# A change to a kernel

A Trainium2 kernel in Tile for eight cores. Each change is traced through the code before it is run; then its result is given, and at the end why.

## The inputs

From the reference program:

~~~python
kernel_name = 'mk_seq_postln_d1_jaxref_r8_b71119'
~~~

The reference program's inputs, by name, type and shape, before any split over the cores:

~~~text
L0_attn_x: bfloat16 [4, 512, 128]
L0_attn_Wq: bfloat16 [128, 128]
L0_attn_Wk: bfloat16 [128, 128]
L0_attn_Wv: bfloat16 [128, 128]
L0_attn_Wg: bfloat16 [128, 128]
L0_attn_Wgk1: bfloat16 [128, 16]
L0_attn_Wgk2: bfloat16 [16, 128]
L0_attn_bgk2: bfloat16 [128]
L0_attn_gamma: bfloat16 [128]
L0_attn_beta: bfloat16 [128]
L0_attn_Wout: bfloat16 [128, 128]
L0_ffn_w1_w: bfloat16 [512, 128]
L0_ffn_w1_s: bfloat16 [512]
L0_ffn_w2_w: bfloat16 [512, 128]
L0_ffn_w2_s: bfloat16 [512]
L0_ffn_h1_w: bfloat16 [512, 512]
L0_ffn_h1_s: bfloat16 [512]
L0_ffn_h2_w: bfloat16 [512, 512]
L0_ffn_h2_s: bfloat16 [512]
L0_ffn_w3_w: bfloat16 [128, 512]
L0_ffn_w3_s: bfloat16 [128]
~~~

## The kernel

This version passes the check below.

~~~python
import ml_dtypes
import numpy as np
import concourse.bass as bass
from concourse import masks, mybir
from concourse.libnrt import CoreAddress, get_dma_mask_from_physical
from concourse.replica_groups import logical_to_physical_core_id
BF = mybir.dt.bfloat16
F32 = mybir.dt.float32
ACTF = mybir.ActivationFunctionType
ALU = mybir.AluOpType
GROUP = [list(range(8))]
def input_shard_spec():
    four = ("core_a", "core_b")
    spec = {"L0_attn_x": (four, None, None)}
    for w in ("w1", "w2"):
        spec["L0_ffn_%s_w" % w] = (four, None)
        spec["L0_ffn_%s_s" % w] = (four,)
    for w in ("h1", "h2"):
        spec["L0_ffn_%s_w" % w] = (four, "hbm")
        spec["L0_ffn_%s_s" % w] = (four,)
    spec["L0_ffn_w3_w"] = (None, four)
    return spec
def _constants():
    p = np.arange(128)
    head = p // 8
    eye = np.eye(128, dtype=np.float32)
    same = (head[:, None] == head[None, :]).astype(np.float32)
    later = (p[:, None] > p[None, :]).astype(np.float32)
    cols = dict(later=later, later_eye=later + eye, same=same, center=eye - 1.0 / 128, half=eye / 2, minus_half=-eye / 2)
    offsets, parts, at = {}, [], 0
    for name, a in cols.items():
        offsets[name] = (at, at + a.shape[1])
        at += a.shape[1]
        parts.append(a)
    table = np.concatenate(parts, axis=1).astype(ml_dtypes.bfloat16)
    masks = np.concatenate([np.zeros_like(same), same], axis=0).astype(ml_dtypes.bfloat16)
    return offsets, table, masks
def kernel(tc, ins, outs):
    nc = tc.nc
    out = outs[0][:]
    I = {k.replace("L0_", ""): v[:] for k, v in ins.items()}
    offsets, table_np, masks_np = _constants()
    first = float(ml_dtypes.bfloat16(0.996 * (128e-5) ** 0.5))
    second = float(ml_dtypes.bfloat16((128e-5 - first ** 2) ** 0.5))
    eps_parts = (first / 128, second / 128)
    table_d = nc.inline_tensor(table_np, name="const_table")
    masks_d = nc.inline_tensor(masks_np, name="const_masks")
    from contextlib import ExitStack
    ENG = mybir.EngineType
    with ExitStack() as ctx:
        sb = ctx.enter_context(tc.sbuf_pool(name="sb", bufs=1))
        ps = ctx.enter_context(tc.psum_pool(name="ps", bufs=1))
        def T(shape, dt=BF, name=None):
            return sb.tile(shape, dt, name=name)
        def bank(n, shape, dt=F32, name=None):
            return ps.tile(shape, dt, name=name, tag="bank%d" % n, bufs=1)
        pe, act, dve, pool, sp_ = nc.tensor, nc.scalar, nc.vector, nc.gpsimd, nc.sync
        WCOLS = 7 * 128
        H1, H2, W1, W2, W3 = 0, 256, 512, 640, 768
        every = T([128, 8, WCOLS], name="every")
        rest = [T([64, 8, 256], BF, name="rest%d" % h) for h in range(2)]
        sched = ctx.enter_context(ExitStack())
        sched.enter_context(tc.manual_schedule(engines={ENG.PE, ENG.DVE, ENG.Activation, ENG.Pool, ENG.SP}))
        pe_half = pe.snap(pe.partition_id() % 2)
        xt = T([128, 2, 2, 128], name="xt")
        tab = T([128, table_np.shape[1]], name="tab")
        mask = T([128, 128], name="mask")
        wgk1 = T([128, 128], name="wgk1")
        wgk2 = T([128, 128], name="wgk2")
        bmat = T([128, 128], name="bmat")
        wk, wq, wv, wg, wo = (T([128, 128], name=n) for n in ("wk", "wq", "wv", "wg", "wo"))
        wsh = T([128, WCOLS], name="wsh")
        srow = T([128, WCOLS], name="srow")
        gbt = T([128, 2], name="gbt")
        s3c = T([128, 1], name="s3c")
        zero = T([128, 512], BF, name="zero")
        dve.memset(wgk2[:], 0.0)
        dve.memset(wgk1[:], 0.0)
        dve.memset(zero[:], 0.0)
        dve.memset(bmat[:], 0.0)
        eye_t = T([128, 128], name="eye_t")
        pool.dma_start(out=wgk2[0:16, :], in_=I["attn_Wgk2"])
        pool.dma_start(out=bmat[0:1, :], in_=I["attn_bgk2"].unsqueeze(0))
        masks.make_identity(nc, eye_t[:])
        eye = eye_t[:]
        def row(src, at, times):
            r = src.unsqueeze(0).unsqueeze(1).to_broadcast((128, times, 128))
            return dict(out=srow[:, at:at + times * 128].rearrange("p (t c) -> p t c", t=times), in_=r)
        act.preload_act_table_set("natural_log_exp_and_others")
        act.dma_start(out=wgk1[:, 0:16], in_=I["attn_Wgk1"])
        sp_.dma_start(out=xt[:], in_=I["attn_x"][0].rearrange("(h p b) j -> p h b j", h=2, p=128, b=2))
        sp_.dma_start(out=wk[:], in_=I["attn_Wk"])
        sp_.dma_start(out=wv[:], in_=I["attn_Wv"])
        pool.dma_start(out=wq[:], in_=I["attn_Wq"])
        sp_.dma_start(out=wsh[:, H1:H1 + 256], in_=I["ffn_h1_w"])
        sp_.dma_start(out=wsh[:, H2:H2 + 256], in_=I["ffn_h2_w"])
        act.dma_start(**row(I["ffn_h1_s"], H1, 2))
        act.dma_start(**row(I["ffn_h2_s"], H2, 2))
        sp_.dma_start(out=wsh[:, W1:W1 + 128], in_=I["ffn_w1_w"])
        sp_.dma_start(out=wsh[:, W2:W2 + 128], in_=I["ffn_w2_w"])
        sp_.dma_start(out=wsh[:, W3:W3 + 128], in_=I["ffn_w3_w"])
        sp_.dma_start(out=s3c[:], in_=I["ffn_w3_s"].unsqueeze(1))
        sp_.dma_start(out=tab[:], in_=table_d[:, :])
        sp_.dma_start(out=wg[:], in_=I["attn_Wg"])
        sp_.dma_start(**row(I["ffn_w1_s"], W1, 1))
        sp_.dma_start(**row(I["ffn_w2_s"], W2, 1))
        sp_.dma_start(out=wo[:], in_=I["attn_Wout"])
        sp_.dma_start(out=gbt[:, 0:1], in_=I["attn_gamma"].unsqueeze(1))
        sp_.dma_start(out=gbt[:, 1:2], in_=I["attn_beta"].unsqueeze(1))
        def const(name):
            a, b = offsets[name]
            return tab[:, a:b]
        nones = T([128, 256], name="nones")
        meanc = T([128, 1], name="meanc")
        eps = T([128, 1], F32, name="eps")
        xo = T([128, 260], name="xo")
        xp_ = T([128, 256], name="xp_")
        gate = T([128, 257], F32, name="gate")
        cum = T([128, 257], F32, name="cum")
        dve.memset(nones[:], -1.0)
        dve.memset(meanc[:], 1.0 / 128)
        dve.memset(eps[:], 1e-5)
        nhalf = T([128, 2], F32, name="nhalf")
        epsc = T([128, 2], name="epsc")
        for n in range(2):
            dve.memset(epsc[:, n:n + 1], eps_parts[n])
        dve.memset(nhalf[:], -0.5)
        dve.memset(xo[:, 256:260], 0.0)
        dve.memset(gate[:, 256:257], 0.0)
        dve.memset(cum[:, 0:1], 1.0)
        for h in range(2):
            dve.memset(rest[h][:, 1:8, :], 0.0)
        warm = bank(7, [128, 512], F32, "warm")
        def heat(n, cols=512):
            for _ in range(n):
                pe.matmul(warm[:, 0:cols], zero[:, 0:128], zero[:, 0:cols], start=True, stop=True)
        heat(1)
        heat(1, 256)
        H = [slice(0, 128), slice(128, 256)]
        xo_ps = bank(4, [128, 256], BF, "xo_ps")
        for b in range(2):
            src = xt[:, bass.ds(pe_half, 1), 1 - b, :].rearrange("p o j -> p (o j)")
            pe.transpose(xo_ps[:, H[b]], src, eye)
        w1T_ps = bank(5, [128, 128], BF, "w1T_ps")
        pe.transpose(w1T_ps[:], wgk1[:], eye)
        xp_ps = bank(6, [128, 256], BF, "xp_ps")
        for b in range(2):
            pe.transpose(xp_ps[:, H[b]], xt[:, 0, 1 - b, :], eye)
        heat(1, 256)
        dve.tensor_copy(xo[:, 0:256], xo_ps[:])
        wgk1T = T([128, 128], name="wgk1T")
        act.mul(wgk1T[:], w1T_ps[:], -1.0)
        act.copy(xp_[:], xp_ps[:])
        own = xo[:, 0:256]
        own_e = xo[:, 128:256]
        own_o = xo[:, 0:128]
        own_shift = xo[:, 0:258].rearrange("p (s c) -> p s c", s=2)[:, :, 0:128]
        prev = [xp_[:, h] for h in H]
        wrepk = T([128, 8, 128], name="wrepk")
        wrepq = T([128, 8, 128], name="wrepq")
        for w, wr in ((wk, wrepk), (wq, wrepq)):
            pool.tensor_copy(
                wr[:].rearrange("i k (h v) -> i k h v", v=8),
                w[:].rearrange("i (h k) -> i k h", k=8).unsqueeze(3).to_broadcast((128, 8, 16, 8)),
            )
        pid = pool.partition_id()
        pool.dma_start(out=mask[:], in_=masks_d[bass.ds((pid % 2) * 128, 128), :])
        w12_ps = bank(5, [128, 128], F32, "w12_ps")
        pe.matmul(w12_ps[:], wgk1T[:], wgk2[:], start=True, stop=True)
        w12 = T([128, 128], name="w12")
        dve.tensor_copy(w12[:], w12_ps[:])
        w12r = T([128, 128], name="w12r")
        dve.tensor_tensor(w12r[:], w12_ps[:], w12[:], ALU.subtract)
        y_ps = bank(3, [128, 256], F32, "y_ps")
        pe.matmul(y_ps[:], bmat[:], nones[:], start=True, stop=False)
        v_ps = bank(4, [128, 256], F32, "v_ps")
        pe.matmul(v_ps[:], wv[:], own, start=True, stop=True)
        pe.matmul(y_ps[:], w12[:], own, start=False, stop=False)
        pe.matmul(y_ps[:], w12r[:], own, start=False, stop=True)
        vv = T([128, 2, 128], name="vv")
        act.copy(vv[:].rearrange("p b t -> p (b t)"), v_ps[:])
        krO, krE = [], []
        def krep(lst, at, cols, name):
            t = bank(at, [128, 4, 128], F32, name)
            g = len(lst)
            for n in range(4):
                pe.matmul(t[:, n, :], wrepk[:, 4 * g + n, :], cols, start=True, stop=True)
            lst.append(t)
        kv_o = T([128, 8, 128], name="kv_o")
        kv_e = T([128, 8, 128], name="kv_e")
        vge = T([128, 128], name="vge")
        def kvmul(dst, src, g, v):
            dve.tensor_tensor(dst[:, 4 * g:4 * g + 4], src[g][:], v.unsqueeze(1).to_broadcast((128, 4, 128)), ALU.mult)
        krep(krO, 0, own_o, "krO")
        yp_ps = bank(5, [128, 2, 128], F32, "yp_ps")
        for b in range(2):
            pe.matmul(yp_ps[:, b, :], nones[:, 0:128], bmat[:], start=True, stop=False)
            pe.matmul(yp_ps[:, b, :], prev[b], w12[:], start=False, stop=False)
            pe.matmul(yp_ps[:, b, :], prev[b], w12r[:], start=False, stop=True)
        ypf = yp_ps[:].rearrange("p b c -> p (b c)")
        krep(krO, 1, own_o, "krO")
        krep(krE, 2, own_e, "krE")
        a_own = T([128, 256], F32, name="a_own")
        e_own = T([128, 256], F32, name="e_own")
        l_own = T([128, 256], F32, name="l_own")
        sp = T([128, 256], F32, name="sp")
        for h in H:
            act.activation(a_own[:, h], y_ps[:, h], ACTF.Abs)
        for h in H:
            act.activation(e_own[:, h], a_own[:, h], ACTF.Exp, scale=-1.0)
        for h in H:
            act.activation(l_own[:, h], e_own[:, h], ACTF.Ln, bias=1.0)
        kvmul(kv_o, krO, 0, vv[:, 0, :])
        for h in H:
            dve.scalar_tensor_tensor(sp[:, h], y_ps[:, h], 0.0, l_own[:, h], ALU.max, ALU.add)
        a_prev = T([128, 256], F32, name="a_prev")
        e_prev = T([128, 256], F32, name="e_prev")
        l_prev = T([128, 256], BF, name="l_prev")
        r_prev = T([128, 256], BF, name="r_prev")
        act.activation(a_prev[:], ypf, ACTF.Abs)
        act.activation(gate[:, H[0]], sp[:, H[0]], ACTF.Exp, scale=-1.0 / 16)
        act.activation(gate[:, H[1]], sp[:, H[1]], ACTF.Exp, scale=-1.0 / 16)
        kvmul(kv_o, krO, 1, vv[:, 0, :])
        dve.tensor_tensor(vge[:], vv[:, 1, :], gate[:, 0:128], ALU.mult)
        pair = T([128, 128], F32, name="pair")
        dve.tensor_tensor(pair[:], gate[:, 0:128], gate[:, 128:256], ALU.mult)
        qr = T([128, 8, 2, 128], name="qr")
        qp = {}
        def qrep(g):
            qp[g] = bank(g % 2, [128, 2, 2, 128], F32, "qp")
            for n in range(2):
                pe.matmul(qp[g][:, n], wrepq[:, 2 * g + n, :], own_shift, start=True, stop=True)
        def qcopy(g):
            act.copy(qr[:, 2 * g:2 * g + 2].rearrange("p k b t -> p (k b t)"), qp[g][:].rearrange("p k b t -> p (k b t)"))
        def qgate(g):
            pool.tensor_tensor(
                qr[:, 2 * g:2 * g + 2, 1, :], qr[:, 2 * g:2 * g + 2, 1, :],
                gate[:, 129:257].unsqueeze(1).to_broadcast((128, 2, 128)), ALU.mult,
            )
        wog = T([128, 128], name="wog")
        wob = T([128, 128], name="wob")
        gbf = T([128, 2], F32, name="gbf")
        wt_ps = bank(4, [128, WCOLS], BF, "wt_ps")
        mine = T([128, WCOLS], name="mine")
        qrep(0)
        krep(krE, 3, own_e, "krE")
        qrep(1)
        u_ps = []
        def ustart(g):
            u_ps.append(bank((6, 2)[g], [128, 4, 128], F32, "u_ps"))
            pe.matmul(u_ps[g][:], eye, kv_o[:, 4 * g:4 * g + 4], start=True, stop=False)
        def uend(g):
            pe.matmul(u_ps[g][:], eye, kv_e[:, 4 * g:4 * g + 4], start=False, stop=True)
        ustart(0)
        for n in range(6):
            pe.transpose(wt_ps[:, n * 128:(n + 1) * 128], wsh[:, n * 128:(n + 1) * 128], eye)
        qcopy(0)
        act.activation(e_prev[:], a_prev[:], ACTF.Exp, scale=-1.0)
        act.activation(r_prev[:], ypf, ACTF.Relu)
        act.activation(l_prev[:], e_prev[:], ACTF.Ln, bias=1.0)
        qcopy(1)
        qgate(0)
        s3f = T([128, 1], F32, name="s3f")
        s3_eye = T([128, 128], name="s3_eye")
        s3_mean = T([128, 128], name="s3_mean")
        pool.tensor_copy(s3f[:], s3c[:])
        pool.tensor_scalar(s3_eye[:], eye, s3f[:], None, ALU.mult)
        pool.tensor_scalar(s3_mean[:], nones[:, 0:128], s3f[:], 1.0 / 128, ALU.mult, ALU.mult)
        pool.tensor_copy(gbf[:], gbt[:])
        qgate(1)
        kvmul(kv_e, krE, 0, vge[:])
        kvmul(kv_e, krE, 1, vge[:])
        kvp_ps = bank(7, [128, 2, 2, 128], F32, "kvp_ps")
        for b in range(2):
            pe.matmul(kvp_ps[:, 0, b, :], prev[b], wk[:], start=True, stop=True)
            pe.matmul(kvp_ps[:, 1, b, :], prev[b], wv[:], start=True, stop=True)
        qrep(2)
        uend(0)
        w3_ps = bank(3, [128, 128], F32, "w3_ps")
        dl_ps = bank(5, [128, 2, 128], F32, "dl_ps")
        for b, first in ((0, "later"), (1, "later_eye")):
            for n, part in enumerate((r_prev, l_prev)):
                pe.matmul(dl_ps[:, b, :], const(first), part[:, 0:128], start=n == 0, stop=False)
                pe.matmul(dl_ps[:, b, :], const("later"), part[:, 128:256], start=False, stop=n == 1)
        ustart(1)
        uend(1)
        pe.matmul(w3_ps[:], wsh[:, W3:W3 + 128], s3_eye[:], start=True, stop=False)
        pe.matmul(w3_ps[:], wsh[:, W3:W3 + 128], s3_mean[:], start=False, stop=True)
        qrep(3)
        decay = T([128, 256], F32, name="decay")
        qcopy(2)
        act.activation(decay[:], dl_ps[:].rearrange("p b c -> p (b c)"), ACTF.Exp, scale=-1.0 / 16)
        kprev = T([128, 2, 128], name="kprev")
        act.copy(kprev[:].rearrange("p b c -> p (b c)"), kvp_ps[:, 0].rearrange("p b c -> p (b c)"))
        act.copy(mine[:, W3:W3 + 128], w3_ps[:])
        qcopy(3)
        qgate(2)
        send = ctx.enter_context(ExitStack())
        cc = send.enter_context(tc.collective(replica_groups=GROUP, shared_outs=[every[:]], sems=1))
        qgate(3)
        S = T([128, 8, 128], name="S")
        prod = T([128, 8, 2, 128], name="prod")
        def scan(k):
            dve.tensor_tensor_scan(S[:, k, :], pair[:], u_ps[k // 4][:, k % 4, :], 0.0, ALU.mult, ALU.add)
        def prods(k, n):
            dve.tensor_tensor(
                prod[:, k:k + n], S[:, k:k + n].unsqueeze(2).to_broadcast((128, n, 2, 128)), qr[:, k:k + n], ALU.mult,
            )
        o_ps = bank(7, [128, 260], F32, "o_ps")
        o_shift = o_ps[:, 0:258].rearrange("p (s c) -> p s c", s=2)[:, :, 0:128]
        def sums(k, n, last=False):
            for kk in range(k, k + n):
                pe.matmul(o_shift, const("center"), prod[:, kk], start=False, stop=last and kk == k + n - 1)
        for k in range(3):
            scan(k)
        vhat = T([128, 2, 128], name="vhat")
        dve.tensor_tensor(vhat[:].rearrange("p b c -> p (b c)"), kvp_ps[:, 1].rearrange("p b c -> p (b c)"), decay[:], ALU.mult)
        scan(3)
        dve.tensor_tensor(mine[:, 0:W3], wt_ps[:, 0:W3], srow[:, 0:W3], ALU.mult)
        g_ps = bank(5, [128, 256], F32, "g_ps")
        pe.matmul(g_ps[:], wg[:], own, start=True, stop=True)
        a_g = T([128, 256], BF, name="a_g")
        g_sb = T([128, 256], BF, name="g_sb")
        e_g = T([128, 256], F32, name="e_g")
        l_g = T([128, 256], BF, name="l_g")
        sig = T([128, 256], F32, name="sig")
        sg = T([128, 256], BF, name="sg")
        st_ps = bank(0, [128, 128], F32, "st_ps")
        for b in range(2):
            pe.matmul(st_ps[:], kprev[:, b, :], vhat[:, b, :], start=b == 0, stop=b == 1)
        q_ps = bank(1, [128, 3, 128], F32, "q_ps")
        pe.matmul(q_ps[:, 0:2, :], wq[:], own, start=True, stop=True)
        pe.matmul(q_ps[:, 2, :], wk[:], own_e, start=True, stop=True)
        woT_ps = bank(4, [128, 128], BF, "woT_ps")
        pe.transpose(woT_ps[:], wo[:], eye)
        qq = T([128, 3, 128], name="qq")
        woT = T([128, 128], name="woT")
        rr = T([128, 256], name="rr")
        a0 = T([128, 128], name="a0")
        act.copy(g_sb[:], g_ps[:])
        act.copy(qq[:], q_ps[:])
        act.activation(a_g[:], g_sb[:], ACTF.Abs)
        act.copy(woT[:], woT_ps[:])
        act.activation(e_g[:], a_g[:], ACTF.Exp, scale=-1.0)
        st_bd = T([128, 128], BF, name="st_bd")
        dve.tensor_tensor(st_bd[:], st_ps[:], mask[:], ALU.mult)
        prods(0, 4)
        dve.tensor_tensor_scan(cum[:, 1:129], pair[:], zero[:, 0:128], 1.0, ALU.mult, ALU.add)
        scan(4)
        scan(5)
        scan(6)
        prods(4, 2)
        scan(7)
        prods(6, 1)
        prods(7, 1)
        pe.matmul(o_ps[:], eye, zero[:, 0:260], start=True, stop=False)
        r_ps = bank(3, [128, 256], F32, "r_ps")
        pe.matmul(r_ps[:], st_bd[:], qq[:, 0:2, :].rearrange("p b t -> p (b t)"), start=True, stop=True)
        qk = T([128, 128], name="qk")
        pool.tensor_tensor(qk[:], qq[:, 2, :], qq[:, 1, :], ALU.mult)
        (recv,) = cc.sems
        inc = cc.remote_dma_broadcast_einops(every[:], mine[:], remote_sem=recv, repeat="R p f -> S p R f")
        cc.wait_inc(recv, inc, acquire=[every[:]])
        send.close()
        pool.tensor_tensor(cum[:, 129:257], gate[:, 128:256], cum[:, 0:128], ALU.mult)
        sums(0, 4)
        a0_ps = bank(0, [128, 128], F32, "a0_ps")
        pe.matmul(a0_ps[:], const("same"), qk[:], start=True, stop=True)
        woc_ps = bank(4, [128, 128], F32, "woc_ps")
        pe.matmul(woc_ps[:], woT[:], const("center"), start=True, stop=True)
        act.copy(rr[:], r_ps[:])
        act.activation(l_g[:], e_g[:], ACTF.Ln, bias=1.0)
        act.copy(a0[:], a0_ps[:])
        act.activation(wob[:], woc_ps[:], ACTF.Copy, scale=gbf[:, 1:2])
        sg_ps = bank(5, [128, 256], F32, "sg_ps")
        pe.matmul(sg_ps[:], const("half"), a_g[:], start=True, stop=False)
        pe.matmul(sg_ps[:], const("minus_half"), g_sb[:], start=False, stop=False)
        pe.matmul(sg_ps[:], eye, l_g[:], start=False, stop=True)
        act.activation(sig[:], sg_ps[:], ACTF.Exp, scale=-1.0)
        act.activation(wog[:], woc_ps[:], ACTF.Copy, scale=gbf[:, 0:1])
        cr = T([128, 256], name="cr")
        dv = T([128, 128], name="dv")
        pool.tensor_tensor(cr[:], rr[:], cum[:, 1:257], ALU.mult)
        pool.tensor_tensor(dv[:], a0[:], vv[:, 1, :], ALU.mult)
        pool.tensor_tensor(sg[:], g_sb[:], sig[:], ALU.mult)
        sums(4, 2)
        xc_ps = bank(6, [128, 2, 128], F32, "xc_ps")
        pe.matmul(o_ps[:, 0:256], const("center"), cr[:], start=False, stop=False)
        sums(6, 1)
        pe.matmul(o_ps[:, 128:256], const("center"), dv[:], start=False, stop=False)
        sums(7, 1, True)
        junk = bank(2, [128, 512], F32, "junk")
        def keep_warm(n, cols=512):
            for _ in range(n):
                pe.matmul(junk[:, 0:cols], zero[:, 0:128], zero[:, 0:cols], start=True, stop=True)
        xres = T([128, 2, 128], F32, name="xres")
        for b in range(2):
            pe.matmul(xc_ps[:, b, :], xo[:, H[b]], const("center"), start=True, stop=False)
            pe.matmul(xc_ps[:, b, :], sg[:, H[b]], wob[:], start=False, stop=True)
        sq = T([128, 256], BF, name="sq")
        act.activation(sq[:], o_ps[:, 0:256], ACTF.Square)
        m = T([128, 256], BF, name="m")
        dve.tensor_tensor(m[:], o_ps[:, 0:256], sg[:], ALU.mult)
        dve.tensor_copy(xres[:].rearrange("p b j -> p (b j)"), xc_ps[:].rearrange("p b j -> p (b j)"))
        var_ps = bank(0, [128, 2], F32, "var_ps")
        a_ps = bank(1, [128, 2, 128], F32, "a_ps")
        for b in range(2):
            pe.matmul(var_ps[:, b:b + 1], sq[:, H[b]], meanc[:], start=True, stop=True)
        for b in range(2):
            pe.matmul(a_ps[:, b, :], m[:, H[b]], wog[:], start=True, stop=True)
        lnv = T([128, 2], F32, name="lnv")
        rstd = T([128, 2], F32, name="rstd")
        act.activation(lnv[:], var_ps[:], ACTF.Ln, bias=eps[:])
        act.activation(rstd[:], lnv[:], ACTF.Exp, scale=-0.5)
        xp = T([128, 2, 128], BF, name="xp")
        xsq = T([128, 2, 128], F32, name="xsq")
        ss1 = T([128, 2], F32, name="ss1")
        ln1 = T([128, 2], F32, name="ln1")
        rs1 = T([128, 2], F32, name="rs1")
        for b in range(2):
            dve.scalar_tensor_tensor(xp[:, b, :], a_ps[:, b, :], rstd[:, b:b + 1], xres[:, b, :], ALU.mult, ALU.add)
        for b in range(2):
            act.activation(xsq[:, b, :], xp[:, b, :], ACTF.Square, scale=128.0 ** -0.5, accum_out=ss1[:, b:b + 1])
        act.activation(ln1[:], ss1[:], ACTF.Ln, bias=eps[:])
        act.activation(rs1[:], ln1[:], ACTF.Exp, scale=-0.5)
        act.preload_act_table_set("silu_and_others")
        x1 = T([128, 2, 128], BF, name="x1")
        x1T_ps = [bank(n, [128, 128], BF, "x1T_ps") for n in (5, 7)]
        x1T = T([128, 256], BF, name="x1T")
        keep_warm(6)
        for b in range(2):
            dve.tensor_scalar(x1[:, b, :], xp[:, b, :], rs1[:, b:b + 1], None, ALU.mult)
            pe.transpose(x1T_ps[b][:], x1[:, b, :], eye)
        for b in range(2):
            dve.tensor_copy(
                x1T[:].rearrange("j (h b p) -> j h b p", h=2, b=2)[:, :, 1 - b, :], x1T_ps[b][:].rearrange("j (h p) -> j h p", h=2),
            )
        def wslot(rank, at):
            return every[:, rank, at:at + 128]
        hid = [[T([128, 4, 128], name="hid%d%d" % (n, b)) for b in range(2)] for n in range(3)]
        th = T([128, 2, 4, 128], name="th")
        at1 = [[(0, 2), (3, 4)], [(5, 7), (1, 6)]]
        for b in range(2):
            for q in range(2):
                p1 = bank(at1[b][q][0], [128, 2, 128], F32, "p1")
                p2 = bank(at1[b][q][1], [128, 2, 128], F32, "p2")
                for w, p, at in ((0, p1, W1), (1, p2, W2)):
                    for n in range(2):
                        pe.matmul(p[:, n, :], wslot(2 * (2 * q + n) + w, at), x1T[:, H[b]], start=True, stop=True)
                act.activation(th[:, b, 2 * q:2 * q + 2, :], p1[:], ACTF.Silu)
                dve.tensor_tensor(hid[0][b][:, 2 * q:2 * q + 2, :], th[:, b, 2 * q:2 * q + 2, :], p2[:], ALU.mult)
        act.preload_act_table_set("gelu_and_others")
        at2 = {(1, 0): (0, 3), (1, 1): (5, 1), (2, 0): (2, 4), (2, 1): (7, 6)}
        def layer(n, b, at):
            for q in range(2):
                acc = bank(at2[n, b][q], [128, 2, 128], F32, "acc%d%d" % (n, b))
                for o in range(2):
                    ob = 2 * q + o
                    for ib in range(4):
                        pe.matmul(acc[:, o, :], wslot(2 * ob + ib // 2, at + 128 * (ib % 2)), hid[n - 1][b][:, ib, :], start=ib == 0, stop=ib == 3)
                act.activation(hid[n][b][:, 2 * q:2 * q + 2, :], acc[:], ACTF.Gelu)
        layer(1, 0, H1)
        layer(1, 1, H1)
        layer(2, 0, H2)
        layer(2, 1, H2)
        cc = send.enter_context(tc.collective(replica_groups=GROUP, shared_outs=[r[:] for r in rest], sems=2))
        ysq = T([128, 130], F32, name="ysq")
        ss2 = T([128, 2], F32, name="ss2")
        rs2 = T([128, 2], F32, name="rs2")
        fin = [T([128, 128], BF, name="fin%d" % h) for h in range(2)]
        y3 = [bank(n, [128, 130], F32, "y3") for n in (0, 5)]
        for b in range(2):
            pe.matmul(y3[b][:, 128:130], nones[:, 0:128], epsc[:], start=True, stop=True)
            pe.matmul(y3[b][:, 0:128], x1T[:, H[b]], eye, start=True, stop=False)
            for ib in range(4):
                pe.matmul(y3[b][:, 0:128], hid[2][b][:, ib, :], wslot(2 * ib, W3), start=False, stop=ib == 3)
            act.activation(ysq[:], y3[b][:], ACTF.Square, scale=128.0 ** -0.5, accum_out=ss2[:, b:b + 1])
            pool.tensor_tensor(rs2[:, b:b + 1], ss2[:, b:b + 1], nhalf[:, 0:1], ALU.pow)
            dve.tensor_scalar(fin[b][:], y3[b][:, 0:128], rs2[:, b:b + 1], None, ALU.mult)
        rows = out.rearrange("a (h p b) j -> p (a h) (b j)", h=2, p=128, b=2)
        for arm in tc.SwitchCoreId(engines=[mybir.EngineType.Pool], n=128):
            rank = arm.logical % 8
            base = arm.logical - rank
            phys = [logical_to_physical_core_id(base + r, 0) for r in range(8)]
            dst = CoreAddress.from_physical(phys[0])
            mask_of = [get_dma_mask_from_physical(c, phys[0]) for c in phys]
            if rank:
                for h in range(2):
                    for b in range(2):
                        cc.remote_dma(
                            rest[h][:, rank, b * 128:b * 128 + 128], fin[h][64 * b:64 * b + 64, :], remote_sem=cc.sems[h],
                            pid=dst.pnc, routing_id=dst.rid, dma_engine_mask=mask_of[rank],
                        )
            else:
                total = 2 * sum(bin(mk).count("1") for mk in mask_of[1:])
                cc.wait_entry_barrier(synchronizes=[r[:] for r in rest])
                for h in range(2):
                    cc.wait_inc(cc.sems[h], total, acquire=[rest[h][:]])
        send.close()
        for h in range(2):
            nc.sync.dma_start(out=rows[64 * h:64 * h + 64, 0, :].rearrange("p (b j) -> b p j", b=2), in_=fin[h][:])
        for h in range(2):
            nc.sync.dma_start(out=rows[64 * h:64 * h + 64, 1:8, :], in_=rest[h][:, 1:8, :])
        sched.close()
~~~

## The check

Each version is built for the chip and then run in the instruction-level simulator with its race detector on. The run must end, and the outputs must be finite and agree with the reference within bounds. A version can fail by a data race, a semaphore race, a deadlock, NaN or inf, wrong values, a read of memory that it has not written, or a refusal by the build. The simulator fills memory that was never written with NaN and refuses most reads of bytes that still belong to an earlier tile. Tile gives a tile its slot at its first write; tiles of one tag take their slots in the order in which the code first writes them, while other ready work may be reordered; a deadlock over slots is found when the kernel is built.

## Change 1, to the kernel above

~~~diff
--- before.py
+++ after.py
@@ -96,10 +96,10 @@
         sp_.dma_start(out=wsh[:, H2:H2 + 256], in_=I["ffn_h2_w"])
         act.dma_start(**row(I["ffn_h1_s"], H1, 2))
         act.dma_start(**row(I["ffn_h2_s"], H2, 2))
+        sp_.dma_start(out=s3c[:], in_=I["ffn_w3_s"].unsqueeze(1))
         sp_.dma_start(out=wsh[:, W1:W1 + 128], in_=I["ffn_w1_w"])
         sp_.dma_start(out=wsh[:, W2:W2 + 128], in_=I["ffn_w2_w"])
         sp_.dma_start(out=wsh[:, W3:W3 + 128], in_=I["ffn_w3_w"])
-        sp_.dma_start(out=s3c[:], in_=I["ffn_w3_s"].unsqueeze(1))
         sp_.dma_start(out=tab[:], in_=table_d[:, :])
         sp_.dma_start(out=wg[:], in_=I["attn_Wg"])
         sp_.dma_start(**row(I["ffn_w1_s"], W1, 1))
@@ -221,9 +221,14 @@
         act.activation(gate[:, H[0]], sp[:, H[0]], ACTF.Exp, scale=-1.0 / 16)
         act.activation(gate[:, H[1]], sp[:, H[1]], ACTF.Exp, scale=-1.0 / 16)
         kvmul(kv_o, krO, 1, vv[:, 0, :])
-        dve.tensor_tensor(vge[:], vv[:, 1, :], gate[:, 0:128], ALU.mult)
         pair = T([128, 128], F32, name="pair")
-        dve.tensor_tensor(pair[:], gate[:, 0:128], gate[:, 128:256], ALU.mult)
+        s3f = T([128, 1], F32, name="s3f")
+        s3_eye = T([128, 128], name="s3_eye")
+        s3_mean = T([128, 128], name="s3_mean")
+        pool.tensor_copy(s3f[:], s3c[:])
+        pool.tensor_scalar(s3_eye[:], eye, s3f[:], None, ALU.mult)
+        pool.tensor_tensor(vge[:], vv[:, 1, :], gate[:, 0:128], ALU.mult)
+        pool.tensor_tensor(pair[:], gate[:, 0:128], gate[:, 128:256], ALU.mult)
         qr = T([128, 8, 2, 128], name="qr")
         qp = {}
         def qrep(g):
@@ -260,11 +265,6 @@
         act.activation(l_prev[:], e_prev[:], ACTF.Ln, bias=1.0)
         qcopy(1)
         qgate(0)
-        s3f = T([128, 1], F32, name="s3f")
-        s3_eye = T([128, 128], name="s3_eye")
-        s3_mean = T([128, 128], name="s3_mean")
-        pool.tensor_copy(s3f[:], s3c[:])
-        pool.tensor_scalar(s3_eye[:], eye, s3f[:], None, ALU.mult)
         pool.tensor_scalar(s3_mean[:], nones[:, 0:128], s3f[:], 1.0 / 128, ALU.mult, ALU.mult)
         pool.tensor_copy(gbf[:], gbt[:])
         qgate(1)
@@ -274,29 +274,38 @@
         for b in range(2):
             pe.matmul(kvp_ps[:, 0, b, :], prev[b], wk[:], start=True, stop=True)
             pe.matmul(kvp_ps[:, 1, b, :], prev[b], wv[:], start=True, stop=True)
-        qrep(2)
         uend(0)
-        w3_ps = bank(3, [128, 128], F32, "w3_ps")
         dl_ps = bank(5, [128, 2, 128], F32, "dl_ps")
         for b, first in ((0, "later"), (1, "later_eye")):
             for n, part in enumerate((r_prev, l_prev)):
                 pe.matmul(dl_ps[:, b, :], const(first), part[:, 0:128], start=n == 0, stop=False)
                 pe.matmul(dl_ps[:, b, :], const("later"), part[:, 128:256], start=False, stop=n == 1)
+        qrep(2)
         ustart(1)
         uend(1)
+        q_ps = bank(3, [128, 3, 128], F32, "q_ps")
+        pe.matmul(q_ps[:, 0:2, :], wq[:], own, start=True, stop=True)
+        pe.matmul(q_ps[:, 2, :], wk[:], own_e, start=True, stop=True)
+        w3_ps = bank(5, [128, 128], F32, "w3_ps")
         pe.matmul(w3_ps[:], wsh[:, W3:W3 + 128], s3_eye[:], start=True, stop=False)
         pe.matmul(w3_ps[:], wsh[:, W3:W3 + 128], s3_mean[:], start=False, stop=True)
         qrep(3)
-        decay = T([128, 256], F32, name="decay")
+        kvsb = T([128, 2, 2, 128], name="kvsb")
+        act.copy(kvsb[:], kvp_ps[:])
+        decay = T([128, 2, 128], F32, name="decay")
+        act.activation(decay[:], dl_ps[:], ACTF.Exp, scale=-1.0 / 16)
         qcopy(2)
-        act.activation(decay[:], dl_ps[:].rearrange("p b c -> p (b c)"), ACTF.Exp, scale=-1.0 / 16)
-        kprev = T([128, 2, 128], name="kprev")
-        act.copy(kprev[:].rearrange("p b c -> p (b c)"), kvp_ps[:, 0].rearrange("p b c -> p (b c)"))
+        qq = T([128, 3, 128], name="qq")
+        act.copy(qq[:], q_ps[:])
         act.copy(mine[:, W3:W3 + 128], w3_ps[:])
-        qcopy(3)
+        vhat = T([128, 2, 128], name="vhat")
+        pool.tensor_tensor(vhat[:], kvsb[:, 1], decay[:], ALU.mult)
         qgate(2)
+        qk = T([128, 128], name="qk")
+        pool.tensor_tensor(qk[:], qq[:, 2, :], qq[:, 1, :], ALU.mult)
         send = ctx.enter_context(ExitStack())
         cc = send.enter_context(tc.collective(replica_groups=GROUP, shared_outs=[every[:]], sems=1))
+        pool.tensor_tensor(cum[:, 129:257], gate[:, 128:256], cum[:, 0:128], ALU.mult)
         qgate(3)
         S = T([128, 8, 128], name="S")
         prod = T([128, 8, 2, 128], name="prod")
@@ -311,13 +320,9 @@
         def sums(k, n, last=False):
             for kk in range(k, k + n):
                 pe.matmul(o_shift, const("center"), prod[:, kk], start=False, stop=last and kk == k + n - 1)
-        for k in range(3):
+        for k in range(4):
             scan(k)
-        vhat = T([128, 2, 128], name="vhat")
-        dve.tensor_tensor(vhat[:].rearrange("p b c -> p (b c)"), kvp_ps[:, 1].rearrange("p b c -> p (b c)"), decay[:], ALU.mult)
-        scan(3)
-        dve.tensor_tensor(mine[:, 0:W3], wt_ps[:, 0:W3], srow[:, 0:W3], ALU.mult)
-        g_ps = bank(5, [128, 256], F32, "g_ps")
+        g_ps = bank(6, [128, 256], F32, "g_ps")
         pe.matmul(g_ps[:], wg[:], own, start=True, stop=True)
         a_g = T([128, 256], BF, name="a_g")
         g_sb = T([128, 256], BF, name="g_sb")
@@ -325,70 +330,64 @@
         l_g = T([128, 256], BF, name="l_g")
         sig = T([128, 256], F32, name="sig")
         sg = T([128, 256], BF, name="sg")
-        st_ps = bank(0, [128, 128], F32, "st_ps")
-        for b in range(2):
-            pe.matmul(st_ps[:], kprev[:, b, :], vhat[:, b, :], start=b == 0, stop=b == 1)
-        q_ps = bank(1, [128, 3, 128], F32, "q_ps")
-        pe.matmul(q_ps[:, 0:2, :], wq[:], own, start=True, stop=True)
-        pe.matmul(q_ps[:, 2, :], wk[:], own_e, start=True, stop=True)
-        woT_ps = bank(4, [128, 128], BF, "woT_ps")
-        pe.transpose(woT_ps[:], wo[:], eye)
-        qq = T([128, 3, 128], name="qq")
         woT = T([128, 128], name="woT")
         rr = T([128, 256], name="rr")
         a0 = T([128, 128], name="a0")
         act.copy(g_sb[:], g_ps[:])
-        act.copy(qq[:], q_ps[:])
+        qcopy(3)
         act.activation(a_g[:], g_sb[:], ACTF.Abs)
-        act.copy(woT[:], woT_ps[:])
-        act.activation(e_g[:], a_g[:], ACTF.Exp, scale=-1.0)
+        dve.tensor_tensor_scan(cum[:, 1:129], pair[:], zero[:, 0:128], 1.0, ALU.mult, ALU.add)
+        prods(0, 4)
+        dve.tensor_tensor(mine[:, 0:W3], wt_ps[:, 0:W3], srow[:, 0:W3], ALU.mult)
         st_bd = T([128, 128], BF, name="st_bd")
+        st_ps = bank(4, [128, 128], F32, "st_ps")
+        woT_ps = bank(0, [128, 128], BF, "woT_ps")
+        pe.transpose(woT_ps[:], wo[:], eye)
+        pe.matmul(o_ps[:], eye, zero[:, 0:260], start=True, stop=False)
+        sums(0, 4)
+        for b in range(2):
+            pe.matmul(st_ps[:], kvsb[:, 0, b, :], vhat[:, b, :], start=b == 0, stop=b == 1)
+        scan(4)
         dve.tensor_tensor(st_bd[:], st_ps[:], mask[:], ALU.mult)
-        prods(0, 4)
-        dve.tensor_tensor_scan(cum[:, 1:129], pair[:], zero[:, 0:128], 1.0, ALU.mult, ALU.add)
-        scan(4)
         scan(5)
         scan(6)
         prods(4, 2)
         scan(7)
         prods(6, 1)
         prods(7, 1)
-        pe.matmul(o_ps[:], eye, zero[:, 0:260], start=True, stop=False)
-        r_ps = bank(3, [128, 256], F32, "r_ps")
+        a0_ps = bank(3, [128, 128], F32, "a0_ps")
+        pe.matmul(a0_ps[:], const("same"), qk[:], start=True, stop=True)
+        r_ps = bank(1, [128, 256], F32, "r_ps")
         pe.matmul(r_ps[:], st_bd[:], qq[:, 0:2, :].rearrange("p b t -> p (b t)"), start=True, stop=True)
-        qk = T([128, 128], name="qk")
-        pool.tensor_tensor(qk[:], qq[:, 2, :], qq[:, 1, :], ALU.mult)
         (recv,) = cc.sems
         inc = cc.remote_dma_broadcast_einops(every[:], mine[:], remote_sem=recv, repeat="R p f -> S p R f")
         cc.wait_inc(recv, inc, acquire=[every[:]])
         send.close()
-        pool.tensor_tensor(cum[:, 129:257], gate[:, 128:256], cum[:, 0:128], ALU.mult)
-        sums(0, 4)
-        a0_ps = bank(0, [128, 128], F32, "a0_ps")
-        pe.matmul(a0_ps[:], const("same"), qk[:], start=True, stop=True)
-        woc_ps = bank(4, [128, 128], F32, "woc_ps")
+        act.copy(woT[:], woT_ps[:])
+        act.activation(e_g[:], a_g[:], ACTF.Exp, scale=-1.0)
+        act.copy(a0[:], a0_ps[:])
+        act.activation(l_g[:], e_g[:], ACTF.Ln, bias=1.0)
+        act.copy(rr[:], r_ps[:])
+        woc_ps = bank(0, [128, 128], F32, "woc_ps")
         pe.matmul(woc_ps[:], woT[:], const("center"), start=True, stop=True)
-        act.copy(rr[:], r_ps[:])
-        act.activation(l_g[:], e_g[:], ACTF.Ln, bias=1.0)
-        act.copy(a0[:], a0_ps[:])
-        act.activation(wob[:], woc_ps[:], ACTF.Copy, scale=gbf[:, 1:2])
         sg_ps = bank(5, [128, 256], F32, "sg_ps")
         pe.matmul(sg_ps[:], const("half"), a_g[:], start=True, stop=False)
         pe.matmul(sg_ps[:], const("minus_half"), g_sb[:], start=False, stop=False)
         pe.matmul(sg_ps[:], eye, l_g[:], start=False, stop=True)
         act.activation(sig[:], sg_ps[:], ACTF.Exp, scale=-1.0)
+        act.activation(wob[:], woc_ps[:], ACTF.Copy, scale=gbf[:, 1:2])
         act.activation(wog[:], woc_ps[:], ACTF.Copy, scale=gbf[:, 0:1])
         cr = T([128, 256], name="cr")
         dv = T([128, 128], name="dv")
+        pool.tensor_tensor(dv[:], a0[:], vv[:, 1, :], ALU.mult)
         pool.tensor_tensor(cr[:], rr[:], cum[:, 1:257], ALU.mult)
-        pool.tensor_tensor(dv[:], a0[:], vv[:, 1, :], ALU.mult)
         pool.tensor_tensor(sg[:], g_sb[:], sig[:], ALU.mult)
         sums(4, 2)
+        pe.matmul(o_ps[:, 128:256], const("center"), dv[:], start=False, stop=False)
+        sums(6, 1)
+        pe.matmul(o_ps[:, 0:256], const("center"), cr[:], start=False, stop=False)
+        sums(7, 1, True)
         xc_ps = bank(6, [128, 2, 128], F32, "xc_ps")
-        pe.matmul(o_ps[:, 0:256], const("center"), cr[:], start=False, stop=False)
-        sums(6, 1)
-        pe.matmul(o_ps[:, 128:256], const("center"), dv[:], start=False, stop=False)
-        sums(7, 1, True)
         junk = bank(2, [128, 512], F32, "junk")
         def keep_warm(n, cols=512):
             for _ in range(n):
@@ -402,7 +401,7 @@
         m = T([128, 256], BF, name="m")
         dve.tensor_tensor(m[:], o_ps[:, 0:256], sg[:], ALU.mult)
         dve.tensor_copy(xres[:].rearrange("p b j -> p (b j)"), xc_ps[:].rearrange("p b j -> p (b j)"))
-        var_ps = bank(0, [128, 2], F32, "var_ps")
+        var_ps = bank(3, [128, 2], F32, "var_ps")
         a_ps = bank(1, [128, 2, 128], F32, "a_ps")
         for b in range(2):
             pe.matmul(var_ps[:, b:b + 1], sq[:, H[b]], meanc[:], start=True, stop=True)
~~~

### Trace

1. Hunks in order.
- The `s3c` load moves ahead of the `wsh` W1, W2 and W3 loads on the SP queue.
- `vge` and `pair` move from DVE to Pool. `s3f` and `s3_eye` move up in front of them, and their old lines go.
- `qrep(2)` (bank 0) moves behind the `dl_ps` matmuls. `q_ps` moves to bank 3, ahead of `w3_ps`, which moves from bank 3 to bank 5.
- `kvsb` replaces `kprev` and copies all of `kvp_ps` (bank 7). `decay` becomes 3-D. `qq`, `vhat` and `qk` come earlier, the last two on Pool.
- `cum[:, 129:257]` on Pool moves up, right after `tc.collective`.
- Four scans run together; `vhat` leaves DVE; `g_ps` moves from bank 5 to bank 6.
- `qcopy(3)` follows `g_sb`. The `cum[:, 1:129]` scan, `prods(0, 4)`, and the `mine` product are reordered. `st_ps` goes to bank 4, `woT_ps` to bank 0, `a0_ps` to bank 3, `r_ps` to bank 1, `woc_ps` to bank 0.
- `dv` comes before `cr`, their matmuls into `o_ps` swap, and `xc_ps` is named later. `var_ps` goes to bank 3.

2. Does the `s3c` move lose a producer? `sp_.dma_start(out=s3c[:], ...)` still precedes `pool.tensor_copy(s3f[:], s3c[:])`, and Tile places the wait. `s3_eye` reads `eye` and `s3f`, both written earlier. `s3_mean` reads `nones` and `s3f`. Closed.

3. Are the Pool operands legal? `vge` reads `vv` and `gate`; `pair` reads two halves of `gate`; `vhat` reads `kvsb[:, 1]` and `decay`; `qk` reads `qq`. All are `sb` tiles. The Trainium skill's GPSIMD reference says that this engine cannot access PSUM. No new Pool line touches a `bank`, because `act.copy(kvsb[:], kvp_ps[:])` brings the PSUM data out first. The shapes agree: `kvsb[:, 1]` and `decay` are both [128, 2, 128]. Closed.

4. Do the early banks form a cycle? PE order from `krep(krE, 3)` is: `qrep(1)` bank 1, `ustart(0)` bank 6, `wt_ps` bank 4, `kvp_ps` bank 7, `uend(0)`, `dl_ps` bank 5, `qrep(2)` bank 0, `ustart(1)` bank 2, `uend(1)`, `q_ps` bank 3, `w3_ps` bank 5, `qrep(3)` bank 1.
- `qrep(2)` needs `qcopy(0)`, which is early on ACT.
- `ustart(1)` needs `kvmul(kv_e, krE, 0, ...)` to release bank 2; `q_ps` needs `kvmul(kv_e, krE, 1, ...)` to release bank 3. Both need `vge`, now on Pool before `qgate(0)`. `vge` waits only for `vv` and `gate`.
- `w3_ps` needs `decay` to have read `dl_ps`. On ACT, `kvsb` and `decay` precede `qcopy(2)`, `qq` and the `w3_ps` copy. Neither needs a later PE instruction.
- `qrep(3)` needs `qcopy(1)`, which is earlier on ACT.
No cycle here.

5. Late banks. `g_ps` in bank 6 waits for `u_ps[0]` to be read by scans 0 to 3. Those need `pair` and `uend(0)`, and all four precede anything on DVE that needs `g_ps`. ACT then does `g_sb`, then `qcopy(3)`, whose `qp[3]` was written before `g_ps`. `woT_ps` in bank 0 follows `qcopy(2)`. `o_ps` in bank 7 follows `kvsb`. `st_ps` in bank 4 follows the read of `wt_ps` by the `mine` product, which on DVE stands before `st_bd`. `a0_ps` in bank 3 follows the `qq` copy; `r_ps` in bank 1 follows `qcopy(3)`; `woc_ps` in bank 0 follows `act.copy(woT[:], ...)`; `sg_ps` in bank 5 follows the `w3_ps` copy; `var_ps` in bank 3 follows `a0`. Closed without a cycle.

6. Could `sums(0, 4)` accumulate before its start? `pe.matmul(o_ps[:], eye, zero[:, 0:260], start=True, stop=False)` is the line above it on PE. It covers all 260 columns, including the shifted columns 129 to 256. `stop` comes in `sums(7, 1, True)`, after both `dv` and `cr`. The swap changes only addition order. The Trainium skill's PSUM page says matmuls without `first_mm` add where the bits are set; the opening matmul set them. Closed.

7. Does `prods(0, 4)` find complete `qr`? It reads `qr` entries 0 to 3, filled by `qcopy(0)`, `qcopy(1)`, `qgate(0)` and `qgate(1)`, all earlier in the code. `prods(4, 2)` reads entries 4 and 5, from group 2; `prods(6, 1)` and `prods(7, 1)` read group 3, copied and gated as follows. In code, `qgate(3)` now stands before `qcopy(3)`: the call `qgate(3)` follows the `cum` line, while `qcopy(3)` follows `act.copy(g_sb[:], g_ps[:])`.

8. What does that order mean? `qgate(3)` reads and writes `qr[:, 6:8, 1, :]`. Its only writer, `qcopy(3)`, is recorded later, so Pool has no producer to wait for. Tile derives dependencies from the recorded accesses, so `qcopy(3)` becomes the successor by write-after-read. `qr` is a fresh `sb` tile, and no earlier line writes entries 6 and 7. Pool therefore reads bytes that were never written. Afterwards `qcopy(3)` would overwrite them with ungated values.

9. The same question for `cum`. `pool.tensor_tensor(cum[:, 129:257], gate[:, 128:256], cum[:, 0:128], ALU.mult)` now stands before `qgate(3)`. Writers of `cum` recorded before it: only `dve.memset(cum[:, 0:1], 1.0)`. The scan `dve.tensor_tensor_scan(cum[:, 1:129], ...)` is recorded after `act.activation(a_g[:], ...)`, further down. For the column at index 0 the value is 1.0. For index 1, a middle index 64 and index 127, nothing has written the bytes. In the version before, the scan preceded this Pool line, so the dependency existed; here it is reversed. Pool precedes the scan on every schedule.

10. How does it surface? `cum`'s bytes belong to no other tile: the pool has `bufs=1` and each name is its own tile. The unwritten columns hold the NaN fill, and Pool reads them in both instructions. If the run went on, `cum[:, 130:257]` would be NaN and would reach `cr`, then `o_ps`. No later line rewrites `cum[:, 129:257]` except column index 128, which the scan covers below that range.

11. Remaining places. The `remote_dma_broadcast_einops` line and its `wait_inc` keep their order; `mine[:, 0:W3]` and `mine[:, W3:]` are both written before it. `kvsb` adds 1024 bytes per partition against 512 for `kprev`: small growth. `st_bd` reads `st_ps` after `scan(4)`, and the `st_ps` matmuls wait on `sums(0, 4)`, which needs `prods(0, 4)`. Closed.

12. Weighing. The banks and Pool operands hold. Two Pool instructions read `sb` bytes ahead of their only recorded writers: `cum[:, 1:128]` first, then `qr` group 3. Both are certain, since the recorded order fixes the dependency. The `cum` line is met first. The forecast is a read of never-written memory, whose visible trace would be NaN.

Verdict before the run: it reads memory that it has not written, or goes out of bounds (chance of passing: 3 in 100).

### Result

The version read memory that it had not written, or went out of bounds.

~~~text
concourse.bass_interp.WorkerFailure: Worker process crashed during simulation: 1 (exit code 1), 2 (exit code 1), 3 (exit code 1), 4 (exit code 1), 5 (exit code 1), 6 (exit code 1), 7 (exit code 1), 8 (exit code 1)
Worker 1 raised RuntimeError: Attempt to read data for sbuf tensor cum_161 (id: 32) accessed memory that's partially uninitialized
(The other workers' errors are in this exception's `raised`, and on stderr.)
~~~

## Trying a fix

Steps 9 and 8 found it: the message's `cum_161` is `cum`, read by Pool before its scan; `qr` group 3 has the same slip. Both Pool lines need their producers ahead of them. Placing them behind the `cum` scan follows both producers and keeps the new bank and engine assignments.

~~~diff
--- before.py
+++ after.py
@@ -306,6 +306,4 @@
         send = ctx.enter_context(ExitStack())
         cc = send.enter_context(tc.collective(replica_groups=GROUP, shared_outs=[every[:]], sems=1))
-        pool.tensor_tensor(cum[:, 129:257], gate[:, 128:256], cum[:, 0:128], ALU.mult)
-        qgate(3)
         S = T([128, 8, 128], name="S")
         prod = T([128, 8, 2, 128], name="prod")
@@ -338,4 +336,6 @@
         act.activation(a_g[:], g_sb[:], ACTF.Abs)
         dve.tensor_tensor_scan(cum[:, 1:129], pair[:], zero[:, 0:128], 1.0, ALU.mult, ALU.add)
+        pool.tensor_tensor(cum[:, 129:257], gate[:, 128:256], cum[:, 0:128], ALU.mult)
+        qgate(3)
         prods(0, 4)
         dve.tensor_tensor(mine[:, 0:W3], wt_ps[:, 0:W3], srow[:, 0:W3], ALU.mult)
~~~

The scan and `qcopy(3)` now precede their Pool readers, and `prods(6, 1)` still follows `qgate(3)`. Neither producer waits for a later Pool line, so no cycle appears. No tile or space is added. What remains is a fault that the crash hid: the bank order late in the kernel, or the extra bfloat16 rounding of the values that `kvsb` passes to `vhat`. The banks recount without a cycle and the rounding is small, so a pass is likely. Chance of passing: 88 in 100.

The patched version passed the check.

The pass confirms that no unwritten read remains and that the new banks and operand moves hold together; the patched version was not run on a chip. The patch cures the fault and adds no surplus order. It gives up only the place right after `tc.collective(...)` for two Pool lines; the `cum` product still precedes the broadcast. The `qgate(3)` move was not tested apart from the `cum` move.

## Why change 1 failed

The rule that decides comes from the recorded order in the code: a read waits only for writes recorded before it, and a write recorded after it becomes its successor, so no wait could supply the values. Before the change, the scan stood ahead of its Pool reader and `qcopy(3)` ahead of `qgate(3)`.

A chip would be harmed too (not run): `cum[:, 130:257]` would be built from stale bytes and pass through `cr` into `o_ps`.

The trace in hindsight. Step 9 decided it, and the result confirmed step 12's ranking. Steps 7 and 8 named a second real fault, which the crash hid; the patched version lacks it as well.

Two wordings are false. Step 10, "except column index 128": the scan writes indices 1 to 128, none of them inside `cum[:, 129:257]`. Step 4, "`vge` waits only for `vv` and `gate`": on Pool it also stands behind `pool.tensor_copy(s3f[:], s3c[:])`, which waits for the `s3c` load. Neither changes the finding.

The patched version keeps the banks of change 1 and passes, so steps 4 and 5 missed no cycle.

To carry over. When an instruction on any engine is moved up past other code, or other code is moved down past it, find for every operand range the line that writes it and check that it is still recorded earlier; here the scan feeding `cum[:, 0:128]` and `qcopy(3)` feeding `qgate(3)` had both fallen behind their readers.
